# A change to a kernel

A Trainium2 kernel in Tile. Each change is traced through the code before it is run; then its result is given, and at the end why.

## The inputs

The reference program's inputs, by name, type and shape:

~~~text
L0_attn_x: float32 [2, 1024, 512]
L0_attn_Wq: float32 [512, 512]
L0_attn_bq: float32 [512]
L0_attn_Wkv: float32 [512, 128]
L0_attn_bkv: float32 [128]
L0_ffn_w1: float32 [1408, 512]
L0_ffn_w2: float32 [1408, 512]
L0_ffn_w3: float32 [512, 1408]
L1_attn_q_w: float32 [512, 512]
L1_attn_kv_w: float32 [256, 512]
L1_attn_c_w: float32 [512, 512]
L1_ffn_w_gate: float32 [512, 2048]
L1_ffn_w_up: float32 [512, 2048]
L1_ffn_w_down: float32 [2048, 512]
~~~

## The kernel

This version passes the check below. Parts that the changes do not touch are left out, as marked.

~~~python
import math
from contextlib import ExitStack
import concourse.bass as bass
import concourse.tile as tile
from concourse import mybir
from concourse.masks import make_causal_mask, make_identity
from concourse._compat import with_exitstack
F32 = mybir.dt.float32
BF16 = mybir.dt.bfloat16
F32R = mybir.dt.float32r
I32 = mybir.dt.int32
AF = mybir.ActivationFunctionType
ALU = mybir.AluOpType
AX = mybir.AxisListType
PSUM = bass.MemoryType.PSUM
P = 128
GT = 4
EPS_LN = 1e-5
@with_exitstack
def two_layer_sandwich(
    ctx: ExitStack,
    tc: tile.TileContext,
# ... lines 23 to 41 left out
):
    nc = tc.nc
    B, T, D = x.shape
    NT = B * T // P
    NG = NT // GT
    TB = T // P
    DC = D // P
    GW = GT * P
    H0 = f0_w1.shape[1]
    HC = H0 // P
    NS = f1_wd.shape[0]
    FF = NS * 4 * P
    xf = x.flatten_outer_dims().rearrange("(t p) d -> p t d", p=P)
    of = out.flatten_outer_dims().rearrange("(t p) d -> p t d", p=P)
    keep = ctx.enter_context(tc.tile_pool(name="keep", bufs=1))
    ps = ctx.enter_context(tc.tile_pool(name="ps", bufs=4, space=PSUM))
    n_o, n_ring = [0], [0]
    def ps_a(name):
        return ps.tile([P, 512], F32, tag="a", name=name)
    def ps_v(name):
        return ps.tile([P, 512], F32, tag="v", name=name, bufs=1)
    def ps_o(name):
        n_o[0] += 1
        if n_o[0] % 4 == 0:
            return ps_v(name)
        return ps.tile([P, 512], F32, tag="o", name=name, bufs=3)
    def ring(name, dtype=F32, shape=(P, 512)):
        n_ring[0] += 1
        if (n_ring[0] - 1) % 7 % 2:
            return ps.tile(list(shape), dtype, tag="o", name=name, bufs=3)
        return ps.tile(list(shape), dtype, tag="a", name=name)
    def ring8(name):
        n_ring[0] += 1
        k = (n_ring[0] - 1) % 8
        if k == 7:
            return ps_v(name)
        if k % 2:
            return ps.tile([P, 512], F32, tag="o", name=name, bufs=3)
        return ps_a(name)
    bank = [ps_a]
    ident = keep.tile([P, P], F32, tag="ident", name="ident")
    make_identity(nc, ident)
    ones = keep.tile([P, P], F32, tag="ones", name="ones")
    nc.gpsimd.memset(ones, 1.0)
    eps_t = keep.tile([P, 1], F32, tag="eps", name="eps_t")
    nc.gpsimd.memset(eps_t, EPS_LN)
    warm = keep.tile([P, 1], F32, tag="warm", name="warm")
    nc.scalar.activation(warm, eps_t, AF.Sqrt)
    x_sb = keep.tile([P, NT, D], F32, tag="x", name="x_sb")
    aw_stack, l0_stack, p0_stack = ExitStack(), ExitStack(), ExitStack()
    p0 = p0_stack.enter_context(tc.tile_pool(name="p0", bufs=1, side="right"))
    w0 = l0_stack.enter_context(tc.tile_pool(name="w0", bufs=1))
    s0 = l0_stack.enter_context(tc.tile_pool(name="s0", bufs=2))
    wq0 = p0.tile([P, DC, D], F32, tag="wq0", name="wq0")
    nc.scalar.dma_start(out=wq0, in_=a0_wq.rearrange("(c p) f -> p c f", p=P))
    wkv0 = p0.tile([P, DC, P], F32, tag="wkv0", name="wkv0")
    nc.scalar.dma_start(out=wkv0, in_=a0_wkv.rearrange("(c p) f -> p c f", p=P))
    w1 = w0.tile([P, DC, H0], F32R, tag="w1", name="w1")
    w2 = w0.tile([P, DC, H0], F32R, tag="w2", name="w2")
    w3 = w0.tile([P, HC, D], F32R, tag="w3", name="w3")
    def big(name, dtype):
        return s0.tile([P, DC * H0], dtype, tag="raw", name=name)
    def load_x(t0, t1):
        for t in range(t0, t1):
            nc.sync.dma_start(out=x_sb[:, t, :], in_=xf[:, t, :])
    def load_w(src, name):
        raw = big(f"raw_{name}", F32)
        s = src.rearrange("(c p) f -> p c f", p=P)
        n, f = s.shape[1:]
        for c in range(0, n, max(1, n // DC)):
            e = min(n, c + max(1, n // DC))
            nc.sync.dma_start(
                out=raw[:, c * f : e * f].rearrange("p (c f) -> p c f", f=f), in_=s[:, c:e, :]
            )
        return raw
    load_x(0, GT)
    bias = p0.tile([64, D + P], F32R, tag="bias", name="bias")
    ones_r = p0.tile([64, P], F32R, tag="ones_r", name="ones_r")
    braw = s0.tile([P, 2 * GW], F32, tag="hl", name="braw", bufs=4)[:64, : D + P]
    bhi = s0.tile([P, 2 * GW], F32R, tag="hl", name="bhi", bufs=4)[:64, : D + P]
# ... lines 122 to 133 left out
    def ln_stats(pool, srcs, name, roots=True):
        n = len(srcs)
        st = pool.tile([P, n, 6], F32, tag=f"st{n}", name=f"st_{name}")
        mv = pool.tile([P, n, 2], F32, tag=f"mv{n}", name=f"mv_{name}", bufs=4)
        rs = pool.tile([P, n], F32, tag=f"rs{n}", name=f"rs_{name}", bufs=4)
# ... lines 139 to 146 left out
    def inverse_root(pool, mv, n, name, rs=None):
        if rs is None:
            rs = pool.tile([P, n], F32, tag=f"rs{n}", name=f"rs_{name}", bufs=4)
        v = pool.tile([P, 2, n], F32, tag=f"nv{n}", name=f"nv_{name}", bufs=1)
        y = pool.tile([P, n], I32, tag=f"ny{n}", name=f"ny_{name}", bufs=1)
# ... lines 152 to 155 left out
        for _ in range(3):
# ... lines 157 to 160 left out
    def ln_apply(dst, src, mv, rs, k):
        nc.vector.tensor_scalar(
            dst, src, mv[:, k, 0:1], rs[:, k : k + 1], ALU.subtract, ALU.mult
        )
    def minus_mean(pool, mv, rs, n):
        nb = pool.tile([P, n], F32, tag=f"nb{n}", name=f"nb{n}", bufs=4)
        nc.vector.scalar_tensor_tensor(nb, mv[:, :, 0], -1.0, rs, ALU.mult, ALU.mult)
        return nb
    def transpose4(src, pt):
        for c in range(4):
            nc.tensor.transpose(pt[:, c * P : (c + 1) * P], src[:, c * P : (c + 1) * P], ident)
    def ln_residual(pool, src, t, name):
        mv, rs = ln_stats(pool, [src], name)
        tmp = pool.tile([P, D], F32, tag="tmp", name=f"tmp_{name}")
        ln_apply(tmp, src, mv, rs, 0)
        nc.gpsimd.tensor_tensor(x_sb[:, t, :], x_sb[:, t, :], tmp, ALU.add)
    NGRP, HPG, HD = 4, 8, 16
    NA = NGRP * HPG
    full = [P, NGRP, HPG, HD]
    ln0, scs, kvs = {}, {}, {}
    def l0_stats(g, ks=range(GT)):
        srcs = [x_sb[:, GT * g + k, :] for k in ks]
        mv, rs = ln_stats(s0, srcs, f"a0_{g}_{ks[0]}")
        for n, k in enumerate(ks):
            ln0[GT * g + k] = (mv, rs, n)
    xTs = {}
    def l0_pre(t):
        xn = s0.tile([P, D], F32, tag="xn", name=f"xna_{t}")
        ln_apply(xn, x_sb[:, t, :], *ln0.pop(t))
        pt = ps_o(f"pt_a0_{t}")
        transpose4(xn, pt)
        xTs[t] = p0.tile([P, DC, P], F32, tag="xT", name=f"xT_{t}", bufs=2)
        nc.scalar.copy(xTs[t].rearrange("p c t -> p (c t)"), pt)
    def l0_post(t):
# ... lines 195 to 200 left out
        kv = p0.tile([P, NGRP, 2, HD], F32, tag="kv", name=f"kv_{t}", bufs=NT - GT)
        nc.scalar.copy(kv.rearrange("p g s d -> p (g s d)"), pkv[:, :P])
        qk = p0.tile([P, NGRP, HPG, HD], F32, tag="qk", name=f"qk_{t}", bufs=2)
# ... lines 204 to 208 left out
        if k == 0:
            scs[g] = p0.tile([P, GT * NA, 1], F32, tag="sc", name=f"sc_{g}", bufs=NG)
# ... lines 211 to 215 left out
    def l0_softmax(g):
        sc = scs.pop(g)
        mx = p0.tile([P, GT * NA], F32, tag="mx", name=f"mx_{g}", bufs=1)
        nc.vector.tensor_reduce(mx, sc, AX.X, ALU.max)
        at = p0.tile([P, GT * NA, 1], F32, tag="at", name=f"at_{g}", bufs=1)
        nc.vector.tensor_tensor(at, sc, mx.unsqueeze(2), ALU.subtract)
        nc.scalar.activation(at, at, AF.Exp, scale=1.0 / math.sqrt(HD))
        sm = p0.tile([P, GT * NA], F32, tag="mx", name=f"sm_{g}", bufs=1)
        nc.vector.tensor_reduce(sm, at, AX.X, ALU.add)
        nc.vector.reciprocal(sm, sm)
        nc.vector.tensor_tensor(at, at, sm.unsqueeze(2), ALU.mult)
        return at
    def l0_values(g, at):
        x = Half()
        x.ao = []
        for k in range(GT):
            ao = p0.tile([P, D], F32, tag="ao", name=f"ao_{g}_{k}", bufs=GT)
# ... lines 233 to 242 left out
    def l0_add(g, x):
        for k in range(GT):
            ln_apply(x.ao[k], x.ao[k], x.mv, x.rs, k)
            xt = x_sb[:, GT * g + k, :]
            nc.gpsimd.tensor_tensor(xt, xt, x.ao[k], ALU.add)
    class Half:
        pass
    NQC = H0
    def junk_tile(name):
        return s0.tile([P, 2, GW], F32, tag="hl", name=name, bufs=4).rearrange("p s t -> p (s t)").bitcast(BF16)
    def quant_sums(raw, name):
        part = s0.tile([P, DC], F32, tag="part", name=f"part_{name}")
        for c in range(DC):
            nc.scalar.activation(
                junk_tile(f"abs_{name}_{c}")[:, :NQC], raw[:, c * NQC : (c + 1) * NQC], AF.Abs,
                accum_out=part[:, c : c + 1],
            )
        return part
    def quant_limits(part, name, pt):
        nc.tensor.matmul(pt[:, :DC], ones, part, start=True, stop=True)
        tot = s0.tile([P, 1], F32, tag="tot", name=f"tot_{name}")
        nc.vector.tensor_reduce(tot, pt[:, :DC], AX.X, ALU.add)
        th = s0.tile([P, 2], F32, tag="th", name=f"th_{name}", bufs=3)
        half = 0.5 / (P * DC * NQC)
        nc.vector.tensor_scalar(th[:, 0:1], tot, half, 0.5e-8, ALU.mult, ALU.add)
        nc.vector.tensor_scalar(th[:, 1:2], th[:, 0:1], -1.0, None, ALU.mult)
        return th
    def quant_apply(wt, raw, th, c):
        w = raw[:, c * NQC : (c + 1) * NQC]
        neg = junk_tile(f"neg_{c}")[:, :NQC]
        nc.vector.tensor_scalar(neg, w, th[:, 1:2], None, ALU.is_lt)
        nc.vector.scalar_tensor_tensor(
            wt.rearrange("p c f -> p (c f)")[:, c * NQC : (c + 1) * NQC],
            w, th[:, 0:1], neg, ALU.is_gt, ALU.subtract,
        )
    def l0_xT_stats(g):
        x = Half()
        x.g = g
        x.mv, x.rs = ln_stats(s0, [x_sb[:, GT * g + k, :] for k in range(GT)], f"f0_{g}")
        x.T = big(f"xTg_{g}", F32R)[:, : 2 * DC * GW].rearrange("p (s c t) -> p s c t", s=2, c=DC)
        x.n = {}
        return x
    def l0_xT_norm(x, k):
        x.n[k] = s0.tile([P, D], F32, tag="xn", name=f"xnf_{x.g}_{k}")
        ln_apply(x.n[k], x_sb[:, GT * x.g + k, :], x.mv, x.rs, k)
    def l0_xT(x, ks, pts):
        for k, pt in zip(ks, pts):
            transpose4(x.n.pop(k), pt)
        for k, pt in zip(ks, pts):
            src = pt.rearrange("p (c t) -> p c t", c=DC)
            cols = slice(k * P, (k + 1) * P)
            nc.scalar.copy(x.T[:, 0, :, cols], src)
            nc.vector.tensor_tensor(
                x.T[:, 1, :, cols], src, x.T[:, 0, :, cols].bitcast(F32), ALU.subtract
            )
    def l0_hidden(g, hc, xT):
# ... lines 299 to 307 left out
        h = s0.tile([P, GW], F32, tag="h", name=f"h0_{g}_{hc}")
        nc.scalar.activation(h, p1, AF.Sigmoid)
        nc.vector.tensor_tensor(h, h, p2, ALU.mult)
        hl = s0.tile([P, 2, GW], F32R, tag="hl", name=f"hl0_{g}_{hc}", bufs=4)
# ... lines 312 to 315 left out
    def l0_out(g, hc, hl):
# ... lines 317 to 324 left out
        if hc == HC - 1:
            po = pos0.pop(g)
            last = g == NG - 1
            pool = aw if last else s0
            mv, rs = ln_stats(pool, po, f"f0o_{g}")
            if last:
                nb = minus_mean(aw, mv, rs, GT)
            for k in range(GT):
                tmp = pool.tile([P, D], F32, tag="xn", name=f"tmp_{g}_{k}", bufs=2)
                if last and k % 2:
                    nc.scalar.activation(
                        tmp, po[k], AF.Identity, scale=rs[:, k : k + 1], bias=nb[:, k : k + 1]
                    )
                else:
                    ln_apply(tmp, po[k], mv, rs, k)
                xt = x_sb[:, GT * g + k, :]
                nc.gpsimd.tensor_tensor(xt, xt, tmp, ALU.add)
    NU = FF // (2 * P)
    HW = GW // 2
    dw = ctx.enter_context(tc.tile_pool(name="dw", bufs=2 * NU, space=bass.MemoryType.DRAM))
    kept, kept_down, pieces = {}, {}, []
    def left_piece(pool, tag, bufs, n, i):
        w = pool.tile([P, 8, 2, P], F32, tag=tag, name=f"wl_{n}_{i}", bufs=bufs)
        nc.sync.dma_start(
            out=w[:, 0:4].rearrange("p b c m -> p (b c m)"), in_=(f1_wg, f1_wu)[i][n]
        )
        kept[n, i] = dw.tile([P, 4, 2, P], F32, tag="kept", name=f"kept_{n}_{i}")
        a11, a12, a22, a21, s1_, s2_, s4_ = (w[:, k] for k in range(7))
        return kept[n, i], w, (
            (s1_, a21, a22, ALU.add), (s2_, s1_, a11, ALU.subtract),
            (a21, a11, a21, ALU.subtract), (s4_, a12, s2_, ALU.subtract),
        )
    def right_piece(pool, tag, bufs, S, j):
        w = pool.tile([P, 8, HW], F32, tag=tag, name=f"wr_{S}_{j}", bufs=bufs)
        nc.sync.dma_start(
            out=w[:, 0:4], in_=f1_wd[S].rearrange("p (b j d) -> p b j d", b=4, j=2)[:, :, j, :]
        )
        if j == 0:
            kept_down[S] = dw.tile([P, 4, 2, HW], F32, tag="keptd", name=f"keptd_{S}", bufs=NS)
        b11, b21, b22, b12, t1, t2, t4 = (w[:, k] for k in range(7))
        return kept_down[S][:, :, j, :], w, (
            (t1, b12, b11, ALU.subtract), (t2, b22, t1, ALU.subtract),
            (b12, b22, b12, ALU.subtract), (t4, b21, t2, ALU.subtract),
        )
# ... lines 369 to 371 left out
    def begin_piece(pool, tag, bufs):
        f, a, b = pieces.pop(0)
        begun.append(f(pool, tag, bufs, a, b))
    def end_piece(k=None):
        if begun:
            to, w, ops = begun[0]
            for op in ops if k is None else ops[k : k + 1]:
                nc.gpsimd.tensor_tensor(*op)
            if k is None or k == 3:
                nc.gpsimd.dma_start(out=to, in_=w[:, 3:7])
                begun.pop(0)
    NH, NKV, DK = 16, 4, 32
    REP = NH // NKV
    QK = D + NKV * DK
    NQ = T // GW
    dq = ctx.enter_context(
        tc.tile_pool(name="dq", bufs=B * NQ, space=bass.MemoryType.DRAM)
    )
    def transposed(src, pt, n=4):
        for c in range(n):
            nc.tensor.transpose(pt[:, c * P : (c + 1) * P], src[:, c * P : (c + 1) * P], ident)
# ... lines 393 to 396 left out
    def a1_start(b):
        st = Batch()
        st.b = b
        st.d, st.k, st.v = {}, {}, {}
        st.ln = {}
        st.oT = {}
        return st
    done = {}
    batches = {}
    def batch(b):
        if b not in batches:
            batches[b] = a1_start(b)
        return batches[b]
    def a1_stats(st, G):
        tiles = [x_sb[:, st.b * TB + G * GT + k, :] for k in range(GT)]
        mv, rs = ln_stats(aw, tiles, f"a1_{st.b}_{G}", roots=False)
        st.ln[G] = mv, rs, minus_mean(aw, mv, rs, GT)
    waiting_adds = []
    hold_adds = [False]
    def soon(f):
        if hold_adds[0]:
            waiting_adds.append(f)
        else:
            f()
    def flush():
        while waiting_adds:
            waiting_adds.pop(0)()
    def project_parts(st, i, on_act=False):
        nm = f"{st.b}_{i}"
        h = Task()
        G, ig = divmod(i, GT)
        cols = slice(ig * P, (ig + 1) * P)
        def first():
            if ig == 0:
                st.d[G] = dq.tile([2, P, NKV + 1, GW], F32, tag="dq", name=f"dq_{nm}")
                pool = aw if st.b == 0 else s1
                st.v[G] = pool.tile([P, GT, NKV * DK], F32, tag="v", name=f"v_{nm}", bufs=NQ)
                if G not in st.ln:
                    a1_stats(st, G)
            mv, rs, nb = st.ln[G]
            xn = aw.tile([P, D], F32, tag="xn", name=f"xn1_{nm}", bufs=2)
            if on_act:
                nc.scalar.activation(
                    xn, x_sb[:, st.b * TB + i, :], AF.Identity, scale=rs[:, ig : ig + 1],
                    bias=nb[:, ig : ig + 1],
                )
            else:
                ln_apply(xn, x_sb[:, st.b * TB + i, :], mv, rs, ig)
            pt = bank[0](f"pxt_{nm}")
            transposed(xn, pt)
            h.xT = aw.tile([P, DC, P], F32, tag="xT", name=f"xT1_{nm}", bufs=2)
            nc.scalar.copy(h.xT.rearrange("p c t -> p (c t)"), pt)
        def second():
# ... lines 450 to 455 left out
            for c in range(DC):
# ... lines 457 to 459 left out
                )
            nc.scalar.copy(st.v[G][:, ig, :], pkv[:, NKV * DK : 2 * NKV * DK])
            h.ra = aw.tile([P, NH + NKV, DK], F32, tag="ra", name=f"ra_{nm}", bufs=2)
            rbs = [
                aw.tile([P, NKV, DK], F32, tag="rbk", name=f"rbk_{nm}"),
                aw.tile([P, D], F32, tag="xn", name=f"rbq_{nm}", bufs=2)
                .rearrange("p (h f) -> p h f", f=DK),
            ]
            for h0, n, ps_qk, ct, sit, rb_h in (
                (NH, NKV, pkv, cos_t, sin_t, rbs[0]), (0, NH, pq, cosq_t, sinq_t, rbs[1])
            ):
                src = ps_qk[:, : n * DK].rearrange("p (h f) -> p h f", f=DK)
# ... lines 472 to 482 left out
        def third():
# ... lines 484 to 488 left out
            hi, lo = [
                aw.tile([P, NKV + 1, P], F32R, tag=f"hl{n}", name=f"hl{n}_{nm}") for n in range(2)
            ]
            for pt, c0, c1 in ((pk, NKV, NKV + 1), (pq, 0, NKV)):
                src = pt[:, : (c1 - c0) * P].rearrange("p (c t) -> p c t", t=P)
                nc.scalar.copy(hi[:, c0:c1, :], src)
# ... lines 495 to 500 left out
    with tc.manual_schedule(engines={mybir.EngineType.PE, mybir.EngineType.Pool}):
# ... lines 502 to 528 left out
        at = l0_softmax(0)
# ... lines 530 to 538 left out
        l0_post(9)
        l0_pre(11)
        quant_apply(w2, raw2, th2, 0)
        l0_post(10)
        xs = l0_xT_stats(0)
        l0_pre(12)
        quant_apply(w2, raw2, th2, 1)
        l0_post(11)
        l0_pre(13)
        quant_apply(w2, raw2, th2, 2)
        l0_post(12)
        l0_pre(14)
        quant_apply(w2, raw2, th2, 3)
        part3 = quant_sums(raw3, "w3")
        l0_post(13)
        l0_pre(15)
        l0_xT_norm(xs, 0)
        l0_xT_norm(xs, 1)
        l0_post(14)
        l0_xT(xs, (0, 1), [ps_o(f"pt_f0_{k}") for k in (0, 1)])
        l0_xT_norm(xs, 2)
        l0_xT_norm(xs, 3)
        th3 = quant_limits(part3, "w3", ps_o("psum_w3"))
        l0_post(15)
        l0_xT(xs, (2, 3), [ps_o(f"pt_f0_{k}") for k in (2, 3)])
        pend = []
        def outs(n):
            for _ in range(n):
                l0_out(*pend.pop(0))
        for g in range(NG):
            nxt = None
            for hc in range(HC):
                pend.append((g, hc, l0_hidden(g, hc, xs.T)))
                if g == 0 and hc == 0:
                    for c in range(DC):
                        quant_apply(w3, raw3, th3, c)
                if g == NG - 1 and hc == HC - 1:
                    parts[GT][1]()
                    parts[GT + 1][0]()
                    parts[GT + 1][1]()
                    parts[GT + 2][0]()
                if hc == HC - 1:
                    outs(2)
                elif hc != 2 and (g > 0 or hc > 2):
                    outs(1)
                if g + 1 < NG:
                    if hc == 2:
                        at = l0_softmax(g + 1)
                        ao = l0_values(g + 1, at)
                    if hc == 3:
                        l0_add(g + 1, ao)
                    if hc == 4:
                        nxt = l0_xT_stats(g + 1)
                    if hc in (6, 7):
                        for k in (0, 1):
                            l0_xT_norm(nxt, 2 * (hc - 6) + k)
                    if hc in (7, 8):
                        ks = (2 * (hc - 7), 2 * (hc - 7) + 1)
                        l0_xT(nxt, ks, [ps_a(f"pt_f{g + 1}_{k}") for k in ks])
                else:
                    if hc == 0:
                        for G in range(NQ):
                            a1_stats(batch(0), G)
                        parts = [project_parts(batch(0), i, on_act=i > GT + 1) for i in range(TB)]
                    if 1 <= hc <= 2 * GT:
                        if hc % 2:
                            parts[hc // 2][0]()
                            if hc > 1:
                                parts[hc // 2 - 1][2]()
                        else:
                            parts[hc // 2 - 1][1]()
                    elif hc == 2 * GT + 1:
                        parts[GT - 1][2]()
                        done[0] = GT
                        parts[GT][0]()
                step = HC * g + hc
                if step <= HC * (NG - 2) + 3:
                    if step % 3 == 2:
                        end_piece()
                    elif step % 3 == 0 and step < HC * (NG - 2) + 2:
                        begin_piece(p0, "wq0", 1)
                if g == NG - 2 and hc == 4:
                    p0_stack.close()
                    aw = aw_stack.enter_context(tc.tile_pool(name="aw", bufs=1, side="right"))
                    wq1 = aw.tile([P, DC, D], F32, tag="wq1", name="wq1")
                    wkv1 = aw.tile([P, DC, 256], F32, tag="wkv1", name="wkv1")
                    nc.sync.dma_start(out=wq1, in_=a1_wq.rearrange("(c p) f -> p c f", p=P))
                    nc.sync.dma_start(out=wkv1, in_=a1_wkv.rearrange("(c p) f -> p c f", p=P))
                    cos_t = aw.tile([P, TB, 32], F32, tag="cos", name="cos_t")
                    sin_t = aw.tile([P, TB, 32], F32, tag="sin", name="sin_t")
                    nc.sync.dma_start(out=cos_t, in_=rope_cos.rearrange("(t p) f -> p t f", p=P))
                    nc.sync.dma_start(out=sin_t, in_=rope_sin.rearrange("(t p) f -> p t f", p=P))
                    cosq_t = aw.tile([P, TB, 32], F32, tag="cosq", name="cosq_t")
                    sinq_t = aw.tile([P, TB, 32], F32, tag="sinq", name="sinq_t")
                    nc.sync.dma_start(out=cosq_t, in_=ropeq_cos.rearrange("(t p) f -> p t f", p=P))
                    nc.sync.dma_start(out=sinq_t, in_=ropeq_sin.rearrange("(t p) f -> p t f", p=P))
            xs = nxt
        outs(len(pend))
    l0_stack.close()
    at_stack = ExitStack()
    wc_pool = at_stack.enter_context(tc.tile_pool(name="wc", bufs=1))
    s1 = at_stack.enter_context(tc.tile_pool(name="s1", bufs=2))
    wc1 = wc_pool.tile([P, DC, D], F32, tag="wc1", name="wc1")
    nc.sync.dma_start(out=wc1, in_=a1_wc.rearrange("(c p) f -> p c f", p=P))
    identb = wc_pool.tile([P, P], BF16, tag="identb", name="identb")
    nc.vector.tensor_copy(identb, ident)
    cmaskb = wc_pool.tile([P, P], BF16, tag="cmaskb", name="cmaskb")
    cmask = s1.tile([P, D], F32, tag="xn", name="cmask", bufs=1)[:, :P]
    make_causal_mask(nc, cmask, mask_val=-3.0e38)
    nc.vector.tensor_copy(cmaskb, cmask)
    onesb = wc_pool.tile([P, P], BF16, tag="onesb", name="onesb")
    nc.gpsimd.memset(onesb, 1.0)
    pms = []
    for k in range(2):
        pm = wc_pool.tile([P, GT, REP, DK], BF16, tag=f"pm{k}", name=f"pm{k}")
        nc.gpsimd.memset(pm, 0.0)
        pms.append(pm)
    n_pm = 0
    def in_pieces(m, name):
        nonlocal n_pm
        pm = pms[n_pm % 2]
        n_pm += 1
        r1 = s1.tile([P, GT, REP], F32, tag="r1", name=f"r1_{name}")
        nc.vector.tensor_copy(pm[:, :, :, 0], m)
        nc.vector.tensor_tensor(r1, m, pm[:, :, :, 0], ALU.subtract)
        nc.vector.tensor_copy(pm[:, :, :, 1], r1)
        nc.vector.tensor_tensor(pm[:, :, :, 2], r1, pm[:, :, :, 1], ALU.subtract)
        return pm
    def pieces_T(pm, name):
        pt = ring(f"pmt_{name}", BF16, (P, GT, P))
        for ii in range(GT):
            nc.tensor.transpose(pt[:, ii, :], pm[:, ii, :, :].rearrange("p r f -> p (r f)"), identb)
        mT = s1.tile([P, GW], BF16, tag="mT", name=f"mT_{name}")
        nc.scalar.copy(mT, pt.rearrange("p i t -> p (i t)"))
        return mT
    def load_q(tk):
        tk.q = s1.tile([P, REP, GW], F32, tag="q4", name=f"q4_{tk.nm}", bufs=4)
        src = tk.st.d[tk.Q][:, :, tk.g, :].rearrange("s (r d) t -> s d r t", r=REP)
        for blk in range(4):
            nc.sync.dma_start(out=tk.q[blk * DK : (blk + 1) * DK], in_=src[blk % 2])
    def load_k(st, G):
        st.k[G] = s1.tile([P, NKV, GW], F32, tag="k4", name=f"k4_{st.b}_{G}", bufs=3)
        src = st.d[G][:, :, NKV, :].rearrange("s (g d) t -> s d g t", g=NKV)
        for blk in range(4):
            nc.sync.dma_start(out=st.k[G][blk * DK : (blk + 1) * DK], in_=src[blk // 2])
    def score_step(tk, ii, ch, heads):
        st, g, i = tk.st, tk.g, GT * tk.Q + ii
        k0 = ch * GW
        k1 = min(k0 + GW, (i + 1) * P)
        w = k1 - k0
        for r in heads:
            pa = ring(f"psc_{tk.nm}_{ii}_{ch}_{r}")
            nc.tensor.matmul(
                pa[:, :w], tk.q.bitcast(F32R)[:, r, ii * P : (ii + 1) * P],
                st.k[ch].bitcast(F32R)[:, g, :w],
                start=True, stop=True,
            )
            if k1 == (i + 1) * P:
                nc.tensor.matmul(
                    pa[:, w - P : w], identb, cmaskb, start=False, stop=True,
                    skip_group_check=True,
                )
            mx = tk.mx[:, ii, r, ch : ch + 1]
            nc.vector.tensor_reduce(mx, pa[:, :w], AX.X, ALU.max, negate=True)
            junk = s1.tile(
                [P, GW], BF16, tag="junk", name=f"junk_{tk.nm}_{ii}_{ch}_{r}", bufs=3
            )
            nc.scalar.activation(
                junk[:, :w], pa[:, :w], AF.Exp, bias=mx, accum_out=tk.sm[:, ii, r, ch : ch + 1]
            )
    LN2, R2 = math.log(2.0), math.sqrt(2.0)
    def minus_log(v, m, name):
        def tmp(tag, dtype=F32):
            return s1.tile([P, GT, REP], dtype, tag=tag, name=f"{tag}_{name}", bufs=1)
        vi = v.bitcast(I32)
        e, f = tmp("lge", I32), tmp("lgf", I32)
        ef, z, z2, p = tmp("lgw"), tmp("lgz"), tmp("lgy"), tmp("lgp")
        nc.vector.tensor_scalar(e, vi, 23, None, ALU.logical_shift_right)
        nc.vector.tensor_scalar(
            f, vi, 0x7FFFFF, 0x3F800000, ALU.bitwise_and, ALU.bitwise_or
        )
        fr = f.bitcast(F32)
        nc.vector.tensor_scalar(ef, e, -LN2, 126.5 * LN2, ALU.mult, ALU.add)
        nc.vector.tensor_scalar(z, fr, R2, None, ALU.add)
        nc.vector.reciprocal(z, z)
        nc.vector.scalar_tensor_tensor(z, fr, R2, z, ALU.subtract, ALU.mult)
        nc.vector.tensor_tensor(z2, z, z, ALU.mult)
        nc.vector.tensor_scalar(p, z2, 1.0 / 9.0, 1.0 / 7.0, ALU.mult, ALU.add)
        nc.vector.tensor_tensor(p, p, z2, ALU.mult)
        nc.vector.scalar_tensor_tensor(p, p, 1.0 / 5.0, z2, ALU.add, ALU.mult)
        nc.vector.scalar_tensor_tensor(p, p, 1.0 / 3.0, z2, ALU.add, ALU.mult)
        nc.vector.scalar_tensor_tensor(p, p, 1.0, z, ALU.add, ALU.mult)
        nc.vector.scalar_tensor_tensor(ef, p, -2.0, ef, ALU.mult, ALU.add)
        nc.vector.tensor_tensor(ef, ef, m, ALU.add)
        return ef
    def shifts(tk):
        m, sm = tk.mx[:, :, :, 0], tk.sm[:, :, :, 0]
        if tk.Q > 0:
            n = tk.Q + 1
            m = s1.tile([P, GT, REP], F32, tag="mfin", name=f"mfin_{tk.nm}")
            nc.vector.tensor_reduce(m, tk.mx[:, :, :, :n], AX.X, ALU.min)
            d = s1.tile([P, GT, REP, n], F32, tag="md", name=f"md_{tk.nm}")
            nc.vector.tensor_tensor(
                d, m.unsqueeze(3).to_broadcast([P, GT, REP, n]), tk.mx[:, :, :, :n], ALU.subtract
            )
            nc.scalar.activation(d, d, AF.Exp)
            nc.vector.tensor_tensor(d, d, tk.sm[:, :, :, :n], ALU.mult)
            sm = s1.tile([P, GT, REP], F32, tag="sfin", name=f"sfin_{tk.nm}")
            nc.vector.tensor_reduce(sm, d, AX.X, ALU.add)
        tk.pm = in_pieces(minus_log(sm, m, tk.nm), tk.nm)
    def maxima_T(tk):
        tk.mT = pieces_T(tk.pm, tk.nm)
    def prob_step(tk, j):
        st, g = tk.st, tk.g
        jj = j - GT * tk.Q
        c0 = max(jj, 0) * P
        pas = [ring(f"pst_{tk.nm}_{j}_{r}") for r in range(REP)]
        for r in range(REP):
            nc.tensor.matmul(
                pas[r][:, c0:],
                st.k[j // GT].bitcast(F32R)[:, g, (j % GT) * P : (j % GT + 1) * P],
                tk.q.bitcast(F32R)[:, r, c0:], start=True, stop=False,
            )
        for r in range(REP):
            rows = slice(DK * r, DK * r + DK)
            nc.tensor.matmul(
                pas[r][:, c0:], onesb[rows, :], tk.mT[rows, c0:], start=False, stop=True
            )
        for pr in range(2):
            p = s1.tile([P, 2, GW], F32, tag="pT", name=f"pT_{tk.nm}_{j}_{pr}", bufs=4)
            for e in range(2):
                nc.scalar.activation(p[:, e, c0:], pas[2 * pr + e][:, c0:], AF.Exp)
            if jj >= 0:
                nc.gpsimd.affine_select(
                    out=p[:, :, c0 : c0 + P], in_=p[:, :, c0 : c0 + P],
                    compare_op=ALU.is_ge, fill=0.0, base=0,
                    pattern=[[0, 2], [1, P]], channel_multiplier=-1,
                )
            tk.pT[j, pr] = p
    def value_step(tk, j):
        st, g = tk.st, tk.g
        c0 = max(j - GT * tk.Q, 0) * P
        last = GT * tk.Q + GT - 1
        if j == 0:
            tk.po = ps_v(f"po_{tk.nm}")
        for r in range(REP):
            nc.tensor.matmul(
                tk.po[DK * r : DK * r + DK, c0:], st.v[j // GT][:, j % GT, g * DK : (g + 1) * DK],
                tk.pT[j, r // 2][:, r % 2, c0:], start=(j == 0), stop=(j == last),
            )
        del tk.pT[j, 0], tk.pT[j, 1]
        if j == last:
            if g == 0:
                st.oT[tk.Q] = s1.tile([P, NKV, GW], F32, tag="oT", name=f"oT_{tk.nm}", bufs=1)
            nc.vector.tensor_copy(st.oT[tk.Q][:, g, :], tk.po)
    def output_parts(st, Q):
        def part(ii):
            nm = f"{st.b}_{Q}_{ii}"
            py = ring(f"py_{nm}")
            for c in range(DC):
                nc.tensor.matmul(
                    py, st.oT[Q][:, c, ii * P : (ii + 1) * P], wc1[:, c, :],
                    start=(c == 0), stop=(c == DC - 1),
                )
            mv, rs = ln_stats(s1, [py], f"y_{nm}", roots=False)
            xt = x_sb[:, st.b * TB + GT * Q + ii, :]
            tmp = s1.tile([P, D], F32, tag="xn", name=f"tmpy_{nm}", bufs=1)
            ln_apply(tmp, py, mv, rs, 0)
            soon(lambda: nc.gpsimd.tensor_tensor(xt, xt, tmp, ALU.add))
        return [lambda ii=ii: part(ii) for ii in range(GT)]
    tw = aw_stack.enter_context(tc.tile_pool(name="tw", bufs=1, side="right"))
    tasks = []
    for b in range(B):
        for Q in range(NQ):
            for g in range(NKV):
                tk = Task()
                tk.b, tk.Q, tk.g, tk.n, tk.nm = b, Q, g, len(tasks), f"{b}_{Q}_{g}"
                tk.pT = {}
                tasks.append(tk)
    due = {}
    def later(step, parts, apart=1):
        for k, f in enumerate(parts):
            due.setdefault(step + k * apart, []).append(f)
    w1a = None
    derived = {}
    def load_unit(n):
        derived[n] = []
        for i, src in enumerate((f1_wg, f1_wu)):
            pool = w1b if n % 3 == 2 else w1a
            w = pool.tile(
                [P, 7, 2, P], F32, tag="w7", name=f"w7_{n}_{i}", bufs=2 if n % 3 == 2 else 4
            )
            nc.sync.dma_start(
                out=w[:, 0:3].rearrange("p b c m -> p (b c m)"), in_=src[n % NU][:, : 6 * P]
            )
            nc.sync.dma_start(out=w[:, 3:7], in_=kept[n % NU, i])
            derived[n].append([w[:, k] for k in range(7)])
    def sides(xT, xd):
        b11, b12 = xT[:, 0:2, :HW], xT[:, 0:2, HW:]
        b21, b22 = xT[:, 2:4, :HW], xT[:, 2:4, HW:]
        nc.vector.tensor_tensor(xd[:, 0], b12, b11, ALU.subtract)
        nc.vector.tensor_tensor(xd[:, 1], b22, xd[:, 0], ALU.subtract)
        nc.vector.tensor_tensor(b12, b22, b12, ALU.subtract)
        nc.vector.tensor_tensor(xd[:, 2], b21, xd[:, 1], ALU.subtract)
        return (b11, b21, b22, xd[:, 0], xd[:, 1], b12, xd[:, 2])
    loaded = [0]
    def finish(b, i):
        done[b] = i + 1
    def load_upto(n):
        while loaded[0] < min(n, len(tasks)):
            tk = tasks[loaded[0]]
            tk.st = batch(tk.b)
            if done.get(tk.b, 0) < GT * (tk.Q + 1):
                return
            if tk.g == 0:
                load_k(tk.st, tk.Q)
            load_q(tk)
            loaded[0] += 1
    with tc.manual_schedule(engines={mybir.EngineType.PE, mybir.EngineType.Pool}):
        s_steps = [
            (tk, ii, ch)
            for tk in tasks for ii in range(GT) for ch in range(tk.Q + 1)
        ]
        t_steps = [(tk, j) for tk in tasks for j in range(GT * tk.Q + GT)]
        first, s_end, n = {}, {}, 0
        for tk in tasks:
            first[tk.n] = n
            n += GT * (tk.Q + 1)
            s_end[tk.n] = n
        pos = 0
        def scores_up_to(n, step, between=lambda: None):
            nonlocal pos
            while pos < min(n, len(s_steps)):
                tk, ii, ch = s_steps[pos]
                if ii == 0 and ch == 0:
                    load_upto(tk.n + 2)
                    assert loaded[0] > tk.n
                    tk.mx = s1.tile([P, GT, REP, NQ], F32, tag="mxs", name=f"mxs_{tk.nm}", bufs=3)
                    tk.sm = s1.tile([P, GT, REP, NQ], F32, tag="sms", name=f"sms_{tk.nm}", bufs=3)
                score_step(tk, ii, ch, range(0, 2))
                between()
                score_step(tk, ii, ch, range(2, REP))
                pos += 1
                if pos == s_end[tk.n]:
                    shifts(tk)
                    later(first[tk.n] - 1, [lambda tk=tk: maxima_T(tk)])
        RATE = 4.0 / 3.0
        def wanted(step):
            return max(
                math.ceil(
                    s_end[tk.n]
                    - RATE * max(0, first[tk.n] - min(5, 3 + tk.n // 2) - step)
                )
                for tk in tasks
            )
        load_upto(2)
        parts[GT][2]()
        finish(0, GT)
        parts[GT + 2][1]()
        parts[GT + 1][2]()
        finish(0, GT + 1)
        bank[0] = ring
        parts[GT + 3][0]()
        scores_up_to(1, -2)
        parts[GT + 3][1]()
        parts[GT + 2][2]()
        finish(0, GT + 2)
        scores_up_to(2, -2)
        parts[GT + 3][2]()
        finish(0, GT + 3)
        scores_up_to(s_end[0], -2)
        scores_up_to(wanted(-1), -1)
        for f in due.pop(-1):
            f()
        n1 = first[NQ * NKV]
        begins = [(1, i, 1+2*i) for i in range(TB)]
        for b, i, at in begins:
            hold = []
            def begin(b=b, i=i, hold=hold):
                hold.extend(project_parts(batch(b), i))
                hold[0]()
            def end(b=b, i=i, hold=hold):
                hold[2]()
                finish(b, i)
            later(at, [begin, lambda hold=hold: hold[1](), flush, end])
        for k in range(len(pieces)):
            later(2 + 4 * k, [lambda: begin_piece(tw, "w8", 2)])
            for i in range(4):
                later(4 + 4 * k + i, [lambda i=i: end_piece(i)])
        assert 4 * len(pieces) + 8 <= len(t_steps) - 3 * GT * NQ
        f1_first = Task()
        def f1_begin():
            nonlocal w1a
            aw_stack.close()
            w1a = ctx.enter_context(tc.tile_pool(name="w1a", bufs=1, side="right"))
            load_unit(0)
            load_unit(1)
            f1_first.xT = w1a.tile([P, DC, GW], F32, tag="xT", name="xTg1_0")
            f1_first.xd = w1a.tile([P, 3, 2, HW], F32, tag="xd", name="xdg1_0")
            f1_first.mv, f1_first.rs = ln_stats(s1, [x_sb[:, k, :] for k in range(GT)], "f1_0", roots=False)
        def f1_tile(k):
            xn = s1.tile([P, D], F32, tag="xn", name=f"xnf1_{k}", bufs=1)
            ln_apply(xn, x_sb[:, k, :], f1_first.mv, f1_first.rs, k)
            pt = ring(f"ptf1_{k}")
            transposed(xn, pt)
            nc.scalar.copy(
                f1_first.xT[:, :, k * P : (k + 1) * P],
                pt.rearrange("p (c t) -> p c t", c=DC),
            )
            if k == GT - 1:
                f1_first.B = sides(f1_first.xT, f1_first.xd)
        later(len(t_steps) - 3 * GT * NQ, [f1_begin])
        for k in range(GT):
            later(len(t_steps) - GT * NQ + k, [lambda k=k: f1_tile(k)])
        prev = []
        def values(step):
            if len(prev) < 2 and step < len(t_steps):
                return
            ptk, pj = prev.pop(0)
            value_step(ptk, pj)
            if pj == GT * ptk.Q + GT - 1 and ptk.g == NKV - 1:
                later(step + 1, output_parts(ptk.st, ptk.Q))
        for step, (tk, j) in enumerate(t_steps):
            hold_adds[0] = True
            prob_step(tk, j)
            flush()
            prev.append((tk, j))
            waiting = [lambda: values(step)]
            def between():
                while waiting:
                    waiting.pop()()
            scores_up_to(wanted(step), step, between)
            between()
            for f in due.pop(step, []):
                f()
        values(len(t_steps))
        while due:
            step = min(due)
            flush()
            for f in due.pop(step):
                f()
        flush()
    at_stack.close()
    w1b = ctx.enter_context(tc.tile_pool(name="w1b", bufs=1))
    s2 = ctx.enter_context(tc.tile_pool(name="s2", bufs=2))
    down = {}
    def load_down(g, S):
        w = w1b.tile([P, 7, 2, HW], F32, tag="wd7", name=f"wd7_{g}_{S}", bufs=2)
        nc.sync.dma_start(
            out=w[:, 0:3].rearrange("p b j d -> p (b j d)"), in_=f1_wd[S][:, : 3 * D]
        )
        nc.sync.dma_start(out=w[:, 3:7], in_=kept_down[S])
        down[g, S] = [w[:, k] for k in range(7)]
    chain, slots = [], [0]
    last = [None]
    def fill(items, n=6):
        chain.extend(items)
        slots[0] = n
    def choose(all=False):
        share = sum(w for w, _ in chain) / max(1, slots[0])
        slots[0] -= 1
        while chain and (all or share > 0.2):
            w, f = chain.pop(0)
            f()
            share -= w
    def product(p, a, b, first=False):
        for c in range(2):
            nc.tensor.matmul(
                p, a[:, c, :], b[:, c, :], start=(first and c == 0), stop=(c == 1),
                skip_group_check=not first,
            )
    def add(d, p):
        nc.vector.tensor_tensor(d, d, p, ALU.add)
    def f1_unit(u, nm, B, w, h, ab, then):
        b11, b21, b22, t1, t2, t3, t4 = B
        gate = w1a.tile([P, 2, GW], F32, tag="gate", name=f"gate_{nm}", bufs=2)
        p5 = w1a.tile([P, 2, HW], F32, tag="p5", name=f"p5_{nm}", bufs=1)
        hu = h.rearrange("p (i u) t -> p u i t", u=2)[:, u]
        au = ab.rearrange("p (i u) t -> p u i t", u=2)[:, u]
        dst = (gate, hu)
        prior = last[0]
        banks = {
            n: [ring8(f"p{n}1_{nm}_{i}")[:, :HW] for i in "gu"]
            for n in ("acb" if prior else "bca")
        }
        pa, pb, pc = banks["a"], banks["b"], banks["c"]
        for i in range(2):
            product(pb[i], w[i][0], b11, first=True)
            nc.scalar.copy(dst[i][:, 0, :HW], pb[i])
            product(pc[i], w[i][4], t1, first=True)
            nc.scalar.copy(p5[:, i, :], pc[i])
            if i == 0 and prior:
                prior.sigmoid()
        if prior:
            prior.multiply()
        choose()
        for i in range(2):
            product(pb[i], w[i][5], t2)
            nc.scalar.copy(dst[i][:, 0, HW:], pb[i])
            product(pa[i], w[i][1], b21, first=True)
            add(dst[i][:, 0, :HW], pa[i])
        if prior:
            prior.size()
        choose()
        for i in range(2):
            product(pb[i], w[i][3], t3)
            nc.scalar.copy(dst[i][:, 1, HW:], pb[i])
            product(pc[i], w[i][6], b22)
            add(dst[i][:, 0, HW:], pc[i])
            add(dst[i][:, 1, HW:], p5[:, i, :])
        choose()
        for i in range(2):
            product(pb[i], w[i][2], t4)
            nc.scalar.copy(dst[i][:, 1, :HW], pb[i])
        me = last[0] = Task()
        me.sigmoid = lambda: nc.scalar.activation(au, gate, AF.Sigmoid)
        def multiply():
            nc.vector.tensor_tensor(gate, gate, au, ALU.mult)
            nc.vector.tensor_tensor(hu, hu, gate, ALU.mult)
        def size():
            nc.scalar.activation(au, hu, AF.Abs)
            if u == 1:
                fill(then(choice(nm, h, ab)))
        me.multiply, me.size = multiply, size
    def f1_hidden(g, S, B, then):
        pool = w1a if S == 0 else s2
        h = pool.tile([P, 4, GW], F32, tag=f"h{S}", name=f"h1_{g}_{S}", bufs=1)
        ab = s2.tile([P, 4, GW], F32, tag="ab", name=f"ab_{g}_{S}", bufs=1)
        for u in range(2):
            n = NU * g + 2 * S + u
            if n + 2 < NU * NG:
                load_unit(n + 2)
            if S < 2 and u == 1:
                load_down(g, S)
            f1_unit(u, f"{g}_{S}_{u}", B, derived.pop(n), h, ab, then)
        return h
    def choice(nm, h, ab):
        ops = []
        def op2(us, *a):
            ops.append((us, lambda: nc.vector.tensor_tensor(*a)))
        g1 = s2.tile([P, 3, GW], BF16, tag="g1", name=f"g1_{nm}", bufs=1)
        g2 = s2.tile([P, 2, GW], BF16, tag="g2", name=f"g2_{nm}", bufs=1)
        g3 = s2.tile([P, GW], BF16, tag="g3", name=f"g3_{nm}", bufs=1)
        op2(1.8, g1, ab[:, 0:3, :], ab[:, 1:4, :], ALU.is_ge)
        op2(1.2, g2, ab[:, 0:2, :], ab[:, 2:4, :], ALU.is_ge)
        op2(0.7, g3, ab[:, 0, :], ab[:, 3, :], ALU.is_ge)
        sa = s2.tile([P, 2, GW], BF16, tag="sa", name=f"sa_{nm}", bufs=1)
        sb = s2.tile([P, 2, GW], BF16, tag="sb", name=f"sb_{nm}", bufs=1)
        op2(0.7, sa, g1[:, 0:2, :], g2, ALU.add)
        op2(0.7, sb, g1[:, 1:3, :], g2, ALU.add)
        op2(0.4, sa[:, 0, :], sa[:, 0, :], g3, ALU.add)
        op2(0.4, sa[:, 1, :], sa[:, 1, :], g1[:, 0, :], ALU.subtract)
        op2(0.4, sb[:, 0, :], g1[:, 2, :], sb[:, 0, :], ALU.subtract)
        op2(0.4, sb[:, 1, :], sb[:, 1, :], g3, ALU.add)
        for j, (s, lim, op) in enumerate((
            (sa[:, 0, :], 2.0, ALU.is_ge), (sa[:, 1, :], 1.0, ALU.is_ge),
            (sb[:, 0, :], 0.0, ALU.is_ge), (sb[:, 1, :], 1.0, ALU.is_le),
        )):
            ops.append((0.7, lambda j=j, s=s, lim=lim, op=op: nc.vector.scalar_tensor_tensor(
                h[:, j, :], s, lim, h[:, j, :], op, ALU.mult
            )))
        return ops
    sums = {}
    def token_sums(g, S, h):
        x = s2.tile([P, 3, 2, HW], F32, tag="hx", name=f"hx_{g}_{S}")
        a11, a12 = h[:, 0:2, :HW], h[:, 2:4, :HW]
        a21, a22 = h[:, 0:2, HW:], h[:, 2:4, HW:]
        sums[S] = (a11, a12, a22, a21, x[:, 0], x[:, 1], x[:, 2])
        return [
            (0.7, lambda a=a: nc.vector.tensor_tensor(*a)) for a in (
                (x[:, 0], a21, a22, ALU.add), (x[:, 1], x[:, 0], a11, ALU.subtract),
                (a21, a11, a21, ALU.subtract), (x[:, 2], a12, x[:, 1], ALU.subtract),
            )
        ]
    def run(items):
        for _, f in items:
            f()
    def f1_down(g, S, k, acc):
        a11, a12, a22, s3_, s1_, s2_, s4_ = sums[S]
        b11, b21, b22, t3, t1, t2, t4 = down[g, S]
        pairs = ((a11, b11), (s1_, t1), (a12, b21), (s2_, t2), (s4_, b22), (s3_, t3), (a22, t4))
        for m, (a, b) in enumerate(pairs):
            for j in range(2):
                start = S == 0 and j == 0 and m % 2 == 0
                nc.tensor.matmul(
                    acc[m // 2][:, m % 2 * HW : (m % 2 + 1) * HW],
                    a[:, j, k * P : (k + 1) * P], b[:, j, :],
                    start=start, stop=True, skip_group_check=not start,
                )
    def f1_collect(nm, acc):
        o = s2.tile([P, 2, GW], F32, tag="xo", name=f"o_{nm}")
        p15 = s2.tile([P, 2, HW], F32, tag="p15", name=f"p15_{nm}", bufs=1)
        e = s2.tile([P, 2, HW], F32, tag="e", name=f"e_{nm}", bufs=1)
        two = [P, 2, HW]
        def halves(t):
            return t.rearrange("p (i d) -> p i d", i=2)
# ... lines 1135 to 1144 left out
        def last_part():
            nc.vector.tensor_tensor(o[:, 1, :HW], acc[3][:, :HW], e[:, 1, :], ALU.add)
        return o, last_part
    def norm_items(srcs, nm, use):
        n = len(srcs)
        st = s2.tile([P, n, 6], F32, tag=f"st{n}", name=f"st_{nm}")
        mv = s2.tile([P, n, 2], F32, tag=f"mv{n}", name=f"mv_{nm}", bufs=4)
        def one(k):
            nc.vector.bn_stats(out=st[:, k, :], in_=srcs[k])
            nc.vector.bn_aggr(out=mv[:, k, :], in_=st[:, k, :])
        return [(0.9, lambda k=k: one(k)) for k in range(n)] + [
            (2.8, lambda: use(mv, inverse_root(s2, mv, n, nm)))
        ]
    def f1_store(g, k, collected, late, final):
        o, finish_o = collected
        def add_x(i, mv, rs):
            t = GT * g + k + 2 * i
            ln_apply(o[:, i, :], o[:, i, :], mv, rs, i)
            nc.gpsimd.tensor_tensor(x_sb[:, t, :], x_sb[:, t, :], o[:, i, :], ALU.add)
            nc.gpsimd.dma_start(out=of[:, t, :], in_=x_sb[:, t, :])
        def use(mv, rs):
            for i in range(2):
                add_x(i, mv, rs)
        if final:
            for i in range(2):
                t = GT * g + k + 2 * i
                mv, rs = ln_stats(s2, [o[:, i, :]], f"f1_{g}_{k}_{i}")
                if i == 0:
# ... lines 1173 to 1177 left out
                    eng, queue = nc.gpsimd, nc.gpsimd
                else:
                    ln_apply(o[:, 1, :], o[:, 1, :], mv, rs, 0)
                    eng, queue = nc.vector, nc.sync
# ... lines 1182 to 1188 left out
        elif g == NG - 1:
            use(*ln_stats(s2, [o[:, i, :] for i in range(2)], f"f1_{g}_{k}"))
        else:
            run(items)
    def f1_norm(g):
        tiles = [x_sb[:, GT * g + k, :] for k in range(GT)]
        pairs = [
            s2.tile([P, 2, D], F32, tag="xo", name=f"xnf1_{g}_{k}") for k in range(GT // 2)
# ... lines 1197 to 1199 left out
        def use(mv, rs):
            got.extend((rs, minus_mean(s2, mv, rs, GT)))
        def scale(k):
            rs, nb = got
            nc.scalar.activation(
                xns[k], tiles[k], AF.Identity, scale=rs[:, k : k + 1], bias=nb[:, k : k + 1]
            )
# ... lines 1207 to 1209 left out
    def f1_xT(g, xns):
        xT = w1a.tile([P, DC, GW], F32, tag="xT", name=f"xTg1_{g}")
        xd = w1a.tile([P, 3, 2, HW], F32, tag="xd", name=f"xdg1_{g}")
        for k in range(GT):
            pt = ring8(f"ptf1_{g}_{k}")
            transpose4(xns[k], pt)
            nc.scalar.copy(
                xT[:, :, k * P : (k + 1) * P], pt.rearrange("p (c t) -> p c t", c=DC)
            )
        return xT, xd
    B = f1_first.B
    E = mybir.EngineType
    with tc.manual_schedule(engines={E.PE, E.Activation, E.DVE, E.SP, E.Pool}):
        for g in range(NG):
# ... lines 1224 to 1226 left out
                def then(ops, S=S):
                    if S == 0:
                        return ops + token_sums(g, 0, hs[0])
                    if S == 1 and more:
                        return ops + norm
                    if S == 2 and more:
                        for k in range(GT):
                            ops.insert(3 * k + 3, scales[k])
                    return ops
# ... lines 1236 to 1247 left out
            if more:
                B = sides(xT, xd)
# ... lines 1250 to 1265 left out
):
# ... lines 1267 to 1269 left out
    def lay(a):
        return np.ascontiguousarray(a)
    def hidden_columns(w):
        w = np.asarray(w)
        d, f = w.shape
        return lay(w.reshape(d, f // 512, 128, 4).transpose(0, 1, 3, 2).reshape(d, f))
    def units(w):
        v = hidden_columns(w).reshape(2, 2, 128, 4, 2, 2, 128)
        v = v.transpose(3, 5, 2, 4, 0, 1, 6)
        b = [v[:, :, :, i, k] for i, k in ((0, 0), (0, 1), (1, 1), (1, 0))]
        return lay(np.stack(b, axis=3).reshape(8, 128, 1024))
    def down(w):
        v = np.asarray(w).reshape(4, 128, 2, 2, 2, 256)
        b = [v[:, :, i, :, k] for i, k in ((0, 0), (1, 0), (1, 1), (0, 1))]
        return lay(np.stack(b, axis=2).reshape(4, 128, 2048))
# ... lines 1285 to 1312 left out
    for name, a in ins.items():
        arrays[f"in_{name}"] = a
        args.append(
            nc.dram_tensor(f"in_{name}", a.shape, mybir.dt.from_np(a.dtype), kind="ExternalInput").ap()
        )
    shape = tuple(np.shape(L0_attn_x))
    args.append(nc.dram_tensor("out", shape, F32, kind="ExternalOutput").ap())
# ... lines 1320 to 1324 left out
~~~

## The check

Each version is built for the chip and then run in the instruction-level simulator with its race detector on. The run must end, and the outputs must be finite and agree with the reference within bounds. A version can fail by a data race, a semaphore race, a deadlock, NaN or inf, wrong values, a read of memory that it has not written, or a refusal by the build. The simulator fills memory that was never written with NaN and refuses most reads of bytes that still belong to an earlier tile. Tile gives a tile its slot at its first write; tiles of one tag take their slots in the order in which the code first writes them, while other ready work may be reordered; a deadlock over slots is found when the kernel is built. The race detector takes semaphore waits and drains, with what follows from them, as order. Queue order serves between TensorE's matmuls and transposes, except in the row-tile case below; on another engine it does not order a compute instruction's write after an earlier compute instruction's read, whatever the distance. It also counts as data races, when nothing orders them, two engines on one PSUM bank and 32-partition quadrant, reads included; two matmuls from different row tiles of one tiling mode into one bank and quadrant; and two Pool instructions in which different Q7 cores both read or both write the same 16 partitions, the cores being counted from each operand's start partition. A wait on an engine's compute instruction covers its earlier compute instructions. Most reads of SBUF or PSUM bytes last written under another tensor's name are refused, padding included.

## Change 1, to the kernel above

~~~diff
--- before.py
+++ after.py
@@ -677,7 +677,7 @@
         for blk in range(4):
             nc.sync.dma_start(out=tk.q[blk * DK : (blk + 1) * DK], in_=src[blk % 2])
     def load_k(st, G):
-        st.k[G] = s1.tile([P, NKV, GW], F32, tag="k4", name=f"k4_{st.b}_{G}", bufs=3)
+        st.k[G] = s1.tile([P, NKV, GW], F32, tag="k4", name=f"k4_{st.b}_{G}", bufs=4)
         src = st.d[G][:, :, NKV, :].rearrange("s (g d) t -> s d g t", g=NKV)
         for blk in range(4):
             nc.sync.dma_start(out=st.k[G][blk * DK : (blk + 1) * DK], in_=src[blk // 2])
@@ -809,7 +809,7 @@
     tw = aw_stack.enter_context(tc.tile_pool(name="tw", bufs=1, side="right"))
     tasks = []
     for b in range(B):
-        for Q in range(NQ):
+        for Q in range(NQ) if b == 0 else reversed(range(NQ)):
             for g in range(NKV):
                 tk = Task()
                 tk.b, tk.Q, tk.g, tk.n, tk.nm = b, Q, g, len(tasks), f"{b}_{Q}_{g}"
@@ -850,8 +850,9 @@
             tk.st = batch(tk.b)
             if done.get(tk.b, 0) < GT * (tk.Q + 1):
                 return
-            if tk.g == 0:
-                load_k(tk.st, tk.Q)
+            for G in range(tk.Q + 1):
+                if G not in tk.st.k:
+                    load_k(tk.st, G)
             load_q(tk)
             loaded[0] += 1
     with tc.manual_schedule(engines={mybir.EngineType.PE, mybir.EngineType.Pool}):
@@ -911,7 +912,7 @@
         for f in due.pop(-1):
             f()
         n1 = first[NQ * NKV]
-        begins = [(1, i, 1+2*i) for i in range(TB)]
+        begins = [(1, i, 2+4*i) for i in range(TB)]
         for b, i, at in begins:
             hold = []
             def begin(b=b, i=i, hold=hold):
@@ -957,7 +958,7 @@
             ptk, pj = prev.pop(0)
             value_step(ptk, pj)
             if pj == GT * ptk.Q + GT - 1 and ptk.g == NKV - 1:
-                later(step + 1, output_parts(ptk.st, ptk.Q))
+                later(step + 1, output_parts(ptk.st, ptk.Q), 2)
         for step, (tk, j) in enumerate(t_steps):
             hold_adds[0] = True
             prob_step(tk, j)
~~~

### Trace

1. The hunks, in order.
 - `load_k`: tag "k4" in `s1` goes from 3 slots to 4.
 - Task list: for b=1 the order of Q is reversed, which affects `t_steps`, `s_steps`, `first`, `s_end`, and the order of the "oT", "q4", "mxs" and "sms" tiles.
 - `load_upto`: K is loaded for every G up to Q that is not yet in `st.k`.
 - `begins`: the batch-1 projections move from step 1+2i to 2+4i.
 - `values`: the four output parts are 2 steps apart instead of 1. They read "oT" (`bufs=1`) and take `ring` banks.

2. Sizes. `first[NQ * NKV]` must exist, 16 tiles are used (`l0_post(15)`), and `parts` reaches GT+3 as the last of TB. That gives B=2, T=1024, NQ=2, TB=8, NG=4, D=512. There are 16 tasks: 0-3 are (0,Q0), 4-7 (0,Q1), 8-11 (1,Q1) and 12-15 (1,Q0). A Q0 task has 4 t_steps and a Q1 task 8. The groups cover t_steps 0-15, 16-47, 48-79 and 80-95, so `first[8]`=48, `first[12]`=80 and `len(t_steps)`=96.

3. K slots. Each "k4" tile is 4*512*4 = 8192 bytes. Four are made in all: (0,0), (0,1), (1,0), (1,1). With four slots none is reused. Task 8 creates (1,0) and (1,1), and task 12 finds G=0 already present. `prob_step` reads `st.k[j // GT]` for j up to 7, and both keys exist by then. Closed.

4. Space, in bytes.
 - `keep`: 512+512+32+32+32768 = 33856.
 - `wc`: 8192+256*3+2048 = 11008.
 - `s1`: v 4096, xn 2048, r1 128, mT 2048, q4 32768, k4 32768, mxs and sms 768, junk 3072, lg* 384, mfin/md/sfin 512, pT 16384, oT 8192, statistics 896. Sum 104064.
 - With `w1a` (w7 28672, xT 8192, xd 6144, gate 8192, p5 2048, h0 8192 = 61440) the total is 210368, against about 208 KiB.
 - With `aw` (about 40000) and `tw` (16384) the total is about 205300.

 The Trainium skill's SBUF page gives about 208 KiB usable on trn2. The printed tiles fit by about 2.5 KB. Parts of `inverse_root`, `ln_stats` and `project_parts` are left out and cannot be added.

5. Does the slower projection miss its consumer? For i=7 the calls fall at steps 30, 31, 32 and 33, so `finish(1, 7)` sets done[1]=8 at step 33. Task 8 has Q=1 and needs done >= 8. Its scores start when `wanted(step)` exceeds 48: 56 - 4/3*(43 - step) > 48 first holds at step 38, and tasks 9 to 12 ask for it only later. The `load_upto(9)` call at task 7, near step 30, returns early at task 8. The call at task 8 then loads tasks 8 and 9. The assertion `loaded[0] > tk.n` holds, five steps clear.

6. Does a projection outlive `aw`? `f1_begin` is at 96-24 = 72, after 33. The "v" tiles of batch 0 in `aw` are last read when t_step 47 is popped, at step 48. The "v" tiles of batch 1 are two in two `s1` slots. Closed.

7. The lag of `values`. At step 0 `prev` has one entry and the call returns. At step 1 it has two and pops t_step 0. So t_step s-1 is popped at step s. `output_parts` of a group is scheduled from one step after its last pop, now with spacing 2.

8. Tag "oT" has one slot. Its first write is `nc.vector.tensor_copy(st.oT[tk.Q][:, g, :], tk.po)` for g=0 at the last j. Does each new write come after the old tile's last `py` matmul?
 - (0,Q0): t_step 15 is popped at 16, parts at 17, 19, 21, 23. Task 4 ends with t_step 23, popped at step 24. The last part is before it.
 - (0,Q1): 47 popped at 48, parts at 49, 51, 53, 55. Task 8 ends with 55, popped at 56. Before it again.
 - (1,Q1): 79 popped at 80, parts at 81, 83, 85, 87. Task 12 is a Q0 task with t_steps 80-83, and 83 is popped at step 84. The new tile's first write is emitted at step 84, with parts 2 and 3 still to come at 85 and 87.

9. Can that write simply wait? The old tile is released only after all its accessors, the `py` matmuls of steps 85 and 87 among them. The copy at step 84 therefore waits for those matmuls. The copy is also the reader of task 12's `tk.po`, from `ps_v`, tag "v", `bufs=1`.

10. What PE does between. The block runs under `manual_schedule` with PE listed, so PE keeps code order. At step 85 `values(85)` pops t_step 84 (task 13, j=0) and `tk.po = ps_v(...)` is followed by its `start=True` matmuls. These need the sole "v" slot, held by task 12's `po` until the blocked copy has read it. The due part of step 85 is emitted after that `value_step`, since `due.pop(step, [])` comes last in the loop body, and part 3 comes at step 87. The chain is: task 13's value matmul waits for the copy, the copy waits for the oT[1] release, and that release waits for `py` matmuls behind the value matmul on PE. It is a cycle.

11. Could a second slot or reordering open it? "oT" is `bufs=1` for every task and "v" is `bufs=1`. `ring` uses only tags "a" and "o", so no other bank can serve `po`. Vector may be reordered here, but the copy lacks its slot, not its turn. PE may not be reordered.

12. The reversed K loads wait on the earlier `dq` writes, which are emitted by step 33. Token indices in `output_parts` use `st.b`, `Q` and `ii`, so the reversed order leaves addresses right. Neither place adds a fault.

13. Weighing. Space is tight but appears to fit, and the projection timing closes. The one fault met on every schedule is the slot cycle at steps 84-87 between the single "oT" slot, the single "v" bank and PE's fixed order. It should be found when the kernel is built, as a deadlock.

Verdict before the run: it deadlocks (chance of passing: 4 in 100).

### Result

The version deadlocked.

~~~text
DeadlockException: Deadlock detected!
Tile oT_1_0_0_8743 (needed by I-8744, InstTensorCopy from kernel.py::793) is waiting for a slot of tag 'oT' of pool 's1' (bufs=1); all of that tag's slots are held by oT_1_1_0_7202.
Tile po_1_0_1_8779 (needed by I-8780, InstMatmult from kernel.py::785) is waiting for a slot of tag 'v' of pool 'ps' (bufs=1); all of that tag's slots are held by po_1_0_0_8494.
If the tiles on a line above must be live at the same time, raise bufs= for their tag or give some of them another tag.
  line 1321, in kernel: with tile.TileContext(nc) as tc:
~~~

## Trying a fix

Steps 8 to 10 of the trace already found this fault. The message names it: `oT_1_0_0` is task 12's tile, refused the slot of `oT_1_1_0`, and `po_1_0_1` is task 13's bank, refused the slot of `po_1_0_0`. The last two `py` parts must precede step 84.

~~~diff
--- before.py
+++ after.py
@@ -959,5 +959,6 @@
             value_step(ptk, pj)
             if pj == GT * ptk.Q + GT - 1 and ptk.g == NKV - 1:
-                later(step + 1, output_parts(ptk.st, ptk.Q), 2)
+                tight = ptk.b == 1 and ptk.Q > 0
+                later(step + (not tight), output_parts(ptk.st, ptk.Q), 1 if tight else 2)
         for step, (tk, j) in enumerate(t_steps):
             hold_adds[0] = True
~~~

The (1,Q1) parts now come at steps 80 to 83, because the due list is popped after `values`. All precede task 12's copy at step 84. The other groups keep spacing 2, with last parts at 23 and 55 before the copies at 24 and 56. No bytes or slots are added. The first part may wait for the fresh copy. The remaining risk is the space total, about 2.5 KB under the limit with some lines left out, or an order fault hidden so far. Chance of passing: 85 in 100.

The patched version passed the check.

The run confirms the build, the slots and the values; it was not run on a chip. The patch cures the fault by moving one group's readers, and gives up spacing 2 for (1,Q1) alone. "The last two `py` parts must precede step 84" is too strict: they need only precede step 85's value matmuls on PE, so 81 to 84 would do. No hunk was tested alone.

## Why change 1 failed

The rule, from the statement of the check: a tile gets its slot at its first write. When a one-slot tag's next write waits for the old tile's readers, no engine in fixed code order may have to pass work that waits on that write before it reaches them.

Before the change, spacing 1 protected these lines. Batch 0's Q=1 group had parts at 49 to 52, and the next `oT` write fell at step 52, ahead of the last part in code, but that part still came before step 53's value matmuls on PE.

On a chip. The build stops while the instructions are being ordered, so no program exists and nothing reaches a chip.

The trace in hindsight. Steps 8 to 10 decided it, and they hold. The recount gives 210368 bytes against about 208 KiB, `done[1]`=8 at step 33 and task 8's first score at step 38, as written. The space sum includes 896 bytes of statistics resting on partly left-out lines. The patched version keeps four "k4" slots, the reversed Q order and the slower `begins`, so its pass settles the doubt about space in the build and bears out the timing of step 5.

To carry over. When readers of a one-slot tile are spread over more steps, list the steps of the old tile's last reader and the next tile's first write for the shortest following group. Then check whether an engine in fixed code order must pass an instruction that waits on that write, directly or through another slot, before it reaches those readers.
